# A change to a kernel

A Trainium2 kernel in raw Bass. Each change is traced through the code before it is run; then its result is given, and at the end why.

## The inputs

From the reference program:

~~~python
kernel_name = 'mk_gnn_resnorm_d4_gnn_r64_822c5d'
~~~

The reference program's inputs, by name, type and shape:

~~~text
x: float32 [100000, 64]
src: int32 [25000]
dst: int32 [25000]
edge_attr_32: float32 [25000, 32]
L0_gnn_mW1: float32 [160, 128]
L0_gnn_mb1: float32 [128]
L0_gnn_mW2: float32 [128, 64]
L0_gnn_mb2: float32 [64]
L0_gnn_uW1: float32 [128, 128]
L0_gnn_ub1: float32 [128]
L0_gnn_uW2: float32 [128, 64]
L0_gnn_ub2: float32 [64]
L1_gnn_W: float32 [64, 64]
L1_gnn_b: float32 [64]
L2_gnn_gamma: float32 [64]
L2_gnn_beta: float32 [64]
L3_gnn_W_edge: float32 [128, 64]
L3_gnn_b_edge: float32 [64]
L3_gnn_W_res: float32 [64, 64]
L3_gnn_b_res: float32 [64]
~~~

## The kernel

This version passes the check below. Parts that the changes do not touch are left out, as marked.

~~~python
def build_gnn(nc, x, src, dst, edge_attr, mW1, mb1, mW2, mb2, uW1, ub1, uW2, ub2,
              W1, b1, gamma, beta, W_edge, b_edge, W_res, b_res, out):
    import concourse.bass as bass
    from concourse import mybir
    from contextlib import ExitStack
    f32 = mybir.dt.float32
    i32 = mybir.dt.int32
    ALU = mybir.AluOpType
    ACT = mybir.ActivationFunctionType
    AX = mybir.AxisListType
    N, D = x.shape
    E, DE = edge_attr.shape
    HID = mW1.shape[1]
    P = 125
    D2 = 2 * D
    CT = 4
    CE = CT * P
    NT = E // P
    STEPS = E // (2 * CE)
    R = 8
    BLOCKS = N // (P * R)
    HALF = NT // 2
    PA = 112
    EPS = 1e-5
# ... lines 25 to 31 stand in the diff
    slot_table = nc.dram_tensor("slot_table", (N, 1), f32, kind="Internal").ap()
    same_row = nc.dram_tensor("same_row", (1, E), f32, kind="Internal").ap()
    forget_row = nc.dram_tensor("forget_row", (1, E), f32, kind="Internal").ap()
    gather_view = [t.rearrange("e (k d) -> (e k) d", k=2) for t in tables]
    ctx = ExitStack()
    with ctx:
        def sb(name, shape, dt=f32):
            return ctx.enter_context(nc.sbuf_tensor(name, shape, dt))
        def sem(name):
            return ctx.enter_context(nc.semaphore(name))
        ident = sb("ident", [128, 128])
        ones_row = sb("ones_row", [1, CE])
        ones2 = sb("ones2", [128, 2])
        center2 = sb("center2", [128, 128])
        w_upd_top = sb("w_upd_top", [128, 128])
        w_upd_bot = sb("w_upd_bot", [128, 128])
        w_upd_agg = sb("w_upd_agg", [128, 128])
        w_out_a = sb("w_out_a", [128, 128])
        w_out_b = sb("w_out_b", [128, 128])
# ... lines 51 to 54 left out
        w_gamma = sb("w_gamma", [128, 128])
        w_l2_dense = sb("w_l2_dense", [128, 128])
        w_l3 = sb("w_l3", [128, 128])
# ... lines 58 to 61 left out
        bias = [sb(f"bias_{l}", [128, 8, D]) for l in range(4)]
        bias_raw = sb("bias_raw", [128, 4, D])
        col_mb1 = sb("col_mb1", [128, 1])
        col_ub1 = sb("col_ub1", [128, 1])
# ... lines 66 to 81 left out
        dst_col = sb("dst_col", [P, NT], i32)
        src_col = sb("src_col", [P, NT], i32)
        last_col = sb("last_col", [P, NT], i32)
# ... lines 85 to 100 stand in the diff
        e_val = two("e_val", [P, CT])
        e_slot = two("e_slot", [P, CT])
        e_fix = two("e_fix", [P, CT])
        e_rows = two("e_rows", [P, CT, D2])
        e_src = two("e_src", [P, CT, D2])
        e_attr = two("e_attr", [P, CT, DE])
        e_mask = two("e_mask", [128, CE])
# ... lines 108 to 110 left out
        e_hidS = two("e_hidS", [128, CE])
        e_msg = two("e_msg", [D, CE])
        e_agg = two("e_agg", [128, CE])
# ... lines 114 to 130 stand in the diff
        ld_i = sem("ld_i")
        k_dve = sem("k_dve")
        k_flags = sem("k_flags")
        k_tr = sem("k_tr")
        k_idx = sem("k_idx")
        k_ready = sem("k_ready")
        flags_out = sem("flags_out")
        slots_clear = sem("slots_clear")
        out_done = sem("out_done")
        def pair(name):
            return [sem(f"{name}_{c}") for c in range(2)]
        slots_set = pair("slots_set")
        slot_idx = pair("slot_idx")
# ... lines 144 to 157 stand in the diff
        prod = pair("prod")
        biased = pair("biased")
        sq = pair("sq")
        summed = pair("summed")
        std = pair("std")
        inv = pair("inv")
        new = pair("new")
# ... lines 165 to 178 stand in the diff
        upd_hid = pair("upd_hid"); upd_relu = pair("upd_relu")
        src_sq = pair("src_sq"); own_sq = pair("own_sq")
        sums = pair("sums"); stat = pair("stat"); raw_std = pair("raw_std"); var_ok = pair("var_ok")
        scaled = pair("scaled"); scaled_tr = pair("scaled_tr"); scaled_T = pair("scaled_T")
# ... lines 183 to 185 left out
        def in_turn(*chains):
            live = list(chains)
            while live:
                for chain in list(live):
                    if next(chain, "end") == "end":
# ... lines 191 to 223 stand in the diff
        def stepper(eng, s, per, t):
            done = [0]
            def step(ins):
                done[0] += 1
                ins.then_inc(s, 1)
                eng.wait_ge(s, per * t + done[0])
            return step
        def rows_dma(eng, o, i, s):
            eng.dma_start(o[0:PA], i[0:PA]).then_inc(s, 16)
            eng.dma_start(o[PA:P], i[PA:P]).then_inc(s, 16)
        def dense_rows(a, n):
            return a[bass.ds(n * (P * R), P * R), :].rearrange("(p r) d -> p r d", r=R)
        def edge_cols(a, t, c):
            return a[0:1, bass.ds(t * (2 * CE) + c * CE, CE)]
        def edge_rows(a, t, c):
            return a[bass.ds(t * (2 * CE) + c * CE, CE), :].rearrange("(j p) d -> p j d", p=P)
        def tile_cols(a, t, c):
            return a[:, bass.ds(t * (2 * CT) + c * CT, CT)]
        @block.sync
        def _(sp):
# ... lines 244 to 270 left out
            ):
                sp.dma_start(o, i).then_inc(ld_w, 16)
            sp.wait_ge(k_flags, 1)
            sp.dma_start(halves(same_row[0, :], 0), same_f[:, :, :]).then_inc(flags_out, 16)
            sp.dma_start(halves(forget_row[0, :], 0), forget_f[:, :, :]).then_inc(flags_out, 16)
            sp.wait_ge(flags_out, 32)
            def load_dense(n):
# ... lines 278 to 290 stand in the diff
                else:
# ... lines 292 to 301 stand in the diff
                rows = e_new[c][:, :, :].rearrange("p (j k) d -> p j (k d)", k=2)
                rows_dma(sp, edge_rows(tables[l], t, c), rows, y.stored[c])
            def step(l, t):
                for c in range(2):
                    load(l, t, c)
                load_dense(base[l] + t)
                if not isinstance(t, int) or t > 0:
# ... lines 309 to 338 stand in the diff
            for c in range(2):
                sp.wait_ge(slots_set[c], 16 * CT * STEPS)
                sp.wait_ge(L[3].stored[c], 16 * CT * STEPS)
            sp.wait_ge(slots_clear, 16)
        @block.gpsimd
        def _(pool):
# ... lines 345 to 352 left out
                pool.memset(w[:, :], 0.0)
            for c in range(2):
                pool.memset(e_agg[c][:, :], 0.0)
# ... lines 356 to 374 stand in the diff
                    ap=e_idx[c][:, k:k + 1], axis=0)).then_inc(s, 16)
            def scatter(table, i, c, k, s):
                pool.indirect_dma_start(out=table, out_offset=bass.IndirectOffsetOnAxis(
                    ap=e_idx[c][:, k:k + 1], axis=0), in_=i, in_offset=None,
                    bounds_check=N - 1, oob_is_err=False).then_inc(s, 16)
            def layer0(t):
                for c in range(2):
# ... lines 382 to 388 stand in the diff
                    for j in range(CT):
                        scatter(slot_table, e_val[c][:, j:j + 1], c, 2 * CT + j, slots_set[c])
# ... lines 391 to 403 stand in the diff
                for c in range(2):
                    again(pool, L[3].stored[c], 16 * CT, t)
                    pool.tensor_copy(e_idx[c][:, CT:2 * CT], tile_cols(last_col, t, c)).then_inc(last_idx[c], 1)
                    pool.wait_ge(last_idx[c], t + 1)
                    pool.wait_ge(new[c], L[3].n0 + t + 1)
# ... lines 409 to 439 left out
        def _(pe):
# ... lines 441 to 447 left out
            def pair_transposes(o, rows, s):
                for q in range(CT):
                    last = pe.transpose(o[:, q * P:(q + 1) * P], rows(q), ident[0:P, 0:P])
                if s is not None:
                    last.then_inc(s, 1)
                return last
            def products(o, width, terms, s):
                for q in range(CT):
                    for k, (a, w) in enumerate(terms):
# ... lines 457 to 485 stand in the diff
                again(pe, biased[c], 1, y.n0 + t)
                pair_transposes(b0, lambda q: e_rows[c][:, q, :], None)
                pe.wait_ge(y.attr[c], 32 * t + 32)
                for q in range(CT):
                    last = pe.transpose(b1[0:DE, q * P:(q + 1) * P], e_attr[c][:, q, :], ident[0:P, 0:P])
                last.then_inc(tr[c], 1)
# ... lines 492 to 503 left out
                pe.matmul(b1[:, 0:CE], w_upd_bot[:, :], e_rowsT[c][:, :], start=True, stop=True).then_inc(upd_hid[c], 1)
# ... lines 505 to 507 left out
            def transpose_sources(y, b1, c, t, width):
                pe.wait_ge(y.got[c], 16 * CT * t + 16 * CT)
                pe.nop(nofuse=True)
                for q in range(CT):
# ... lines 512 to 522 stand in the diff
                pe.wait_ge(scanned[c], y.n0 + t + 1)
                again(pe, biased[c], 1, y.n0 + t)
                products(b0, D2, ((e_agg[c], w_l1[:, :]),), prod[c])
            def layer2(t, c):
                y, (b0, b1) = L[2], e_bank[c]
                again(pe, scaled_T[c], 1, t)
                pe.wait_ge(src_sq[c], t + 1)
                transpose_sources(y, b1, c, t, D2)
# ... lines 531 to 545 stand in the diff
                products(b0, D2, ((e_srcT[c], w_gamma[:, :]),), prod[c])
            def layer3(t, c):
# ... lines 548 to 553 left out
                pe.matmul(b1[0:D, 0:CE], w_xj[:, :], e_srcT[c][:, :], start=True, stop=True)
                pe.matmul(b0[0:D, 0:CE], w_xi[:, :], e_rowsT[c][:, :], start=True, stop=True).then_inc(vz[c], 1)
# ... lines 556 to 562 stand in the diff
            def norm(o_sq, u, var, o_std, biased, squared, summed, stded, k):
                act.wait_ge(biased, k)
                act.activation(o_sq, u, ACT.Square).then_inc(squared, 1)
# ... lines 566 to 597 stand in the diff
                                biased[c], sq[c], summed[c], std[c], y.n0 + t + 1)
            def rows_T(l, t, c):
                act.wait_ge(tr[c], L[l].n0 + t + 1)
                act.activation(e_rowsT[c][:, :], e_bank[c][0][:, 0:CE], ACT.Copy).then_inc(rowsT[c], 1)
            def layer0(t, c):
# ... lines 603 to 605 left out
                act.activation(e_hid[c][:, :], e_bank[c][0][:, 0:CE], ACT.Relu, bias=col_mb1[:, :]).then_inc(msg_relu[c], 1)
# ... lines 607 to 612 left out
                act.activation(e_hidS[c][:, :], e_bank[c][1][:, 0:CE], ACT.Relu, bias=col_ub1[:, :]).then_inc(upd_relu[c], 1)
                yield
                yield from tail(0, t, c, 2 * CT)
            def layer1(t, c):
                yield
                yield from tail(1, t, c, 2 * CT)
# ... lines 619 to 629 stand in the diff
                act.activation(e_srcT[c][:, :], e_bank[c][1][:, 0:CE], ACT.Copy).then_inc(scaled_T[c], 1)
                yield
                yield from tail(2, t, c, 2 * CT)
            def layer3(t, c):
                rows_T(3, t, c)
                yield
                act.wait_ge(z_in[c], t + 1)
# ... lines 637 to 643 stand in the diff
            dve.wait_ge(k_ident, 2)
            dve.wait_ge(ld_i, 16 * 8)
# ... lines 646 to 665 left out
            for h in range(2):
                a, b = h * D, (h + 1) * D
                center(center2[a:b, a:b], ident[a:b, a:b], a, b)
# ... lines 669 to 674 stand in the diff
                for r in range(1, 8):
                    link(dve.tensor_copy(bias[l][:, r, :], bias[l][:, 0, :]))
# ... lines 677 to 681 left out
            dve.engine_nop().then_inc(k_idx, 1)
            dve.engine_nop().then_inc(k_ready, 1)
            def norm(o_var, i_sq, o_inv, i_std, o_new, u, squared, summed, stded, inverted, normed, k):
                dve.wait_ge(squared, k)
                dve.tensor_reduce(o_var, i_sq, AX.X, ALU.add).then_inc(summed, 1)
                dve.wait_ge(stded, k)
                dve.reciprocal(o_inv, i_std).then_inc(inverted, 1)
# ... lines 689 to 730 stand in the diff
                if l == 2:
                    dve.tensor_tensor(e_u[c][:, :, :], e_bank[c][0][0:P, :].rearrange("p (r d) -> p r d", d=D),
                                      e_u[c][:, :, :], ALU.add).then_inc(biased[c], 1)
                    return
                dve.tensor_tensor(e_u[c][:, 0:width, :], e_bank[c][0][0:P, 0:width * D].rearrange("p (r d) -> p r d", d=D),
                                  bias[l][0:P, 0:width, :], ALU.add).then_inc(biased[c], 1)
            def tail(l, t, c):
                y = L[l]
                width = CT if l == 3 else 2 * CT
# ... lines 740 to 762 stand in the diff
                yield
# ... lines 764 to 808 stand in the diff
                yield
                tail(2, t, c)
            def layer3(t, c):
                dve.wait_ge(tr[c], L[3].n0 + t + 1)
# ... lines 813 to 833 stand in the diff
def kernel(**inputs):
    import numpy as _np
# ... lines 836 to 848 left out
~~~

## The check

Each version is built for the chip and then run in the instruction-level simulator with its race detector on. The run must end, and the outputs must be finite and agree with the reference within bounds. A version can fail by a data race, a semaphore race, a deadlock, NaN or inf, wrong values, a read of memory that it has not written, or a refusal by the build. The simulator fills memory that was never written with NaN and refuses most reads of bytes that still belong to an earlier tile.

## Change 1, to the kernel above

~~~diff
--- before.py
+++ after.py
@@ -25,7 +25,7 @@
     STD_EPS_INV = 1.0 / EPS
     FAR = 1048576.0
     N_LOADS = 23
-    STAT_STEPS = 18
+    STAT_STEPS = 9
     LOW = -3.0e38
     assert BLOCKS == 4 * STEPS and NT == 2 * HALF and D2 == 128 and HID == 128
     tables = [nc.dram_tensor(f"edge_rows_{l}", (E, D2), f32, kind="Internal").ap() for l in range(3)]
@@ -85,16 +85,17 @@
         source_row = sb("source_row", [P, NT], i32)
         edge2_i = sb("edge2_i", [P, NT], i32)
         edge2 = sb("edge2", [P, NT])
+        inv_n = sb("inv_n", [P, NT])
+        inv_n1 = sb("inv_n1", [P, NT])
         d_rows = sb("d_rows", [P, R * D])
-        d_rowsT = [sb(f"d_rowsT{h}", [128, CE]) for h in range(2)]
+        d_rowsT = [sb(f"d_rowsT{l}", [128, CE]) for l in range(4)]
         d_hid = [sb(f"d_hid{h}", [128, CE]) for h in range(2)]
-        d_u = [sb(f"d_u{h}", [P, R, D]) for h in range(2)]
-        d_sq = [sb(f"d_sq{h}", [P, R, D]) for h in range(2)]
-        d_x = [sb(f"d_x{l}", [P, R, D]) for l in range(3)]
-        d_out = sb("d_out", [P, R, D])
-        d_var = [sb(f"d_var{h}", [P, R]) for h in range(2)]
-        d_std = [sb(f"d_std{h}", [P, R]) for h in range(2)]
-        d_inv = [sb(f"d_inv{h}", [P, R]) for h in range(2)]
+        d_u = [sb(f"d_u{l}", [P, R, D]) for l in range(4)]
+        d_sq = [sb(f"d_sq{l}", [P, R, D]) for l in range(4)]
+        d_x = [sb(f"d_x{l}", [P, R, D]) for l in range(4)]
+        d_var = [sb(f"d_var{l}", [P, R]) for l in range(4)]
+        d_std = [sb(f"d_std{l}", [P, R]) for l in range(4)]
+        d_inv = [sb(f"d_inv{l}", [P, R]) for l in range(4)]
         def two(name, shape, dt=f32):
             return [sb(f"{name}{c}", shape, dt) for c in range(2)]
         e_idx = two("e_idx", [P, 3 * CT], i32)
@@ -114,17 +115,15 @@
         e_deg = two("e_deg", [1, CE])
         e_u = two("e_u", [P, 2 * CT, D])
         e_sq = two("e_sq", [P, 2 * CT, D])
+        e_own = two("e_own", [P, CT, D])
         e_new = two("e_new", [P, 2 * CT, D])
         e_var = two("e_var", [P, 2 * CT])
         e_std = two("e_std", [P, 2 * CT])
         e_inv = two("e_inv", [P, 2 * CT])
-        e_small = two("e_small", [P, 12, CT])
-        e_mean2 = two("e_mean2", [P, CT, 2])
-        e_rstd2 = two("e_rstd2", [P, CT, 2])
+        e_small = two("e_small", [P, 8, CT])
         bank = [ctx.enter_context(nc.psum_tensor(f"bank{i}", [128, 512], f32)) for i in range(8)]
-        d_bank = bank[0:3]
-        d_bank_b = bank[7]
-        e_bank = [bank[3:5], bank[5:7]]
+        d_bank = bank[0:4]
+        e_bank = [bank[4:6], bank[6:8]]
         k_zero = sem("k_zero")
         k_ident = sem("k_ident")
         ld_w = sem("ld_w")
@@ -144,14 +143,21 @@
         slot_got = pair("slot_got")
         slot_fix = pair("slot_fix")
         src_known = pair("src_known")
+        count_flag = pair("count_flag")
+        count_scan = pair("count_scan")
+        count_col = pair("count_col")
+        count_step = pair("count_step")
         d_load, d_hm, d_relu, d_store = [
             sem(f"dense_{n}") for n in ("loaded", "hidden", "relu", "stored")]
         d_tr, d_ev, d_mm, d_us, d_sqs, d_vs, d_sd, d_iv, d_xs = [
-            pair(f"dense_{n}") for n in ("transposed", "evacuated", "product", "biased", "squared", "summed", "std",
-                                         "inverse", "normed")]
+            [sem(f"dense_{n}{l}") if l != 1 or n not in ("transposed", "evacuated", "product") else None for l in range(4)]
+            for n in ("transposed", "evacuated", "product", "biased", "squared", "summed", "std", "inverse", "normed")]
         class Layer:
             pass
         L = [Layer() for _ in range(4)]
+        idx = pair("idx")
+        flag = pair("flag")
+        own_rows = pair("own_rows")
         tr = pair("tr")
         scanned = pair("scanned")
         rowsT = pair("rowsT")
@@ -165,14 +171,10 @@
         for l, y in enumerate(L):
             y.n0 = l * STEPS
             y.r0 = STEPS if l == 3 else 0
-            y.idx = pair(f"idx{l}")
             y.got = pair(f"got{l}")
-            y.flag = pair(f"flag{l}")
             y.stored = pair(f"stored{l}")
             if l == 0:
                 y.attr = pair("attr0")
-            else:
-                y.rows = pair(f"rows{l}")
         attr_T = pair("attr_T")
         msg_hid = pair("msg_hid"); msg_relu = pair("msg_relu")
         msg_out = pair("msg_out"); msg_sb = pair("msg_sb")
@@ -191,33 +193,24 @@
                         live.remove(chain)
         base = {0: 0, "slots": STEPS, 1: 2 * STEPS, 2: 3 * STEPS}
         def phases(eng, dense, layers, slots):
-            a, b = dense
-            def step0(t):
-                n = base[0] + t
-                if isinstance(t, int):
-                    in_turn(layers[0](t, 0), layers[0](t, 1), a(n))
-                else:
-                    in_turn(layers[0](t, 0), layers[0](t, 1), a(n), b(n - 1))
-            def step_slots(t):
-                n = base["slots"] + t
-                if slots is not None:
-                    slots(t)
-                in_turn(a(n), b(n - 1))
-            def step1(t):
-                n = base[1] + t
-                in_turn(layers[1](t, 0), layers[1](t, 1), a(n), b(n - 1))
-            def step2(t):
-                n = base[2] + t
-                in_turn(layers[2](t, 0), layers[2](t, 1), a(n), b(n - 1))
-            def step3(t):
-                if isinstance(t, int):
-                    in_turn(layers[3](t, 0), layers[3](t, 1), b(BLOCKS - 1))
-                else:
-                    in_turn(layers[3](t, 0), layers[3](t, 1))
-            for step in (step0, step_slots, step1, step2, step3):
-                step(0)
-                with eng.Fori(1, STEPS) as t:
-                    step(t)
+            def dense_at(n):
+                return [dense[l](n - l) for l in range(4) if not isinstance(n, int) or 0 <= n - l < BLOCKS]
+            def run(first, peeled, step):
+                for t in range(peeled):
+                    step(first, t)
+                with eng.Fori(peeled, STEPS) as t:
+                    step(first, t)
+            def layer_step(l):
+                def step(first, t):
+                    in_turn(layers[l](t, 0), layers[l](t, 1), *(dense_at(first + t) if l < 3 or isinstance(t, int) else ()))
+                return step
+            def slots_step(first, t):
+                in_turn(slots(t, 0), slots(t, 1), *dense_at(first + t))
+            run(base[0], 3, layer_step(0))
+            run(base["slots"], 1, slots_step)
+            run(base[1], 1, layer_step(1))
+            run(base[2], 1, layer_step(2))
+            run(BLOCKS, 3, layer_step(3))
         def again(eng, s, per, t):
             if not isinstance(t, int) or t > 0:
                 eng.wait_ge(s, per * t)
@@ -278,13 +271,13 @@
                 again(sp, d_tr[0], 1, n)
                 rows_dma(sp, d_rows[:, :].rearrange("p (r d) -> p r d", r=R), dense_rows(x, n), d_load)
             def store_dense(n):
-                sp.wait_ge(d_xs[1], 2 * n + 2)
-                rows_dma(sp, dense_rows(out, n), d_out, d_store)
+                sp.wait_ge(d_xs[3], n + 1)
+                rows_dma(sp, dense_rows(out, n), d_x[3], d_store)
             def load(l, t, c):
                 y = L[l]
                 again(sp, scanned[c], 1, y.n0 + t)
-                flag = forget_row if l == 3 else same_row
-                sp.dma_start(e_mask[c][:, :], edge_cols(flag, t, c)[0, :].partition_broadcast(128)).then_inc(y.flag[c], 16)
+                flags = forget_row if l == 3 else same_row
+                sp.dma_start(e_mask[c][:, :], edge_cols(flags, t, c)[0, :].partition_broadcast(128)).then_inc(flag[c], 16)
                 if l == 0:
                     again(sp, tr[c], 1, t)
                     rows_dma(sp, e_attr[c], edge_rows(edge_attr, t, c), y.attr[c])
@@ -292,10 +285,10 @@
                     if l == 1:
                         again(sp, biased[c], 1, y.n0 + t)
                     elif l == 2:
-                        again(sp, scaled[c], 1, t)
+                        again(sp, scaled_tr[c], 1, t)
                     else:
                         again(sp, tr[c], 1, y.n0 + t)
-                    rows_dma(sp, e_rows[c], edge_rows(tables[l - 1], t, c), y.rows[c])
+                    rows_dma(sp, e_rows[c], edge_rows(tables[l - 1], t, c), own_rows[c])
             def store(l, t, c):
                 y = L[l]
                 sp.wait_ge(new[c], y.n0 + t + 1)
@@ -309,30 +302,38 @@
                     for c in range(2):
                         store(l, t - 1, c)
                 if l > 0 or not isinstance(t, int):
-                    store_dense(base[l] + t - 2)
+                    store_dense(base[l] + t - 4)
             def after_layer(l):
                 for c in range(2):
                     store(l, STEPS - 1, c)
                 for c in range(2):
                     sp.wait_ge(L[l].stored[c], 32 * STEPS)
-            step(0, 0)
-            step(0, 1)
-            with sp.Fori(2, STEPS) as t:
+            def slots_step(t):
+                for c in range(2):
+                    again(sp, count_scan[c], 1, t)
+                    sp.dma_start(e_mask[c][0:1, :], edge_cols(same_row, t, c)).then_inc(count_flag[c], 16)
+                load_dense(base["slots"] + t)
+                store_dense(base["slots"] + t - 4)
+            for t in range(4):
+                step(0, t)
+            with sp.Fori(4, STEPS) as t:
                 step(0, t)
             after_layer(0)
-            with sp.Fori(0, STEPS) as t:
-                load_dense(base["slots"] + t)
-                store_dense(base["slots"] + t - 2)
+            slots_step(0)
+            with sp.Fori(1, STEPS) as t:
+                slots_step(t)
+            for c in range(2):
+                sp.wait_ge(count_scan[c], STEPS)
             for l in (1, 2):
                 step(l, 0)
                 with sp.Fori(1, STEPS) as t:
                     step(l, t)
                 after_layer(l)
-            for c in range(2):
-                load(3, 0, c)
-            store_dense(BLOCKS - 2)
-            store_dense(BLOCKS - 1)
-            with sp.Fori(1, STEPS) as t:
+            for t in range(4):
+                for c in range(2):
+                    load(3, t, c)
+                store_dense(BLOCKS - 4 + t)
+            with sp.Fori(4, STEPS) as t:
                 for c in range(2):
                     load(3, t, c)
             sp.wait_ge(d_store, 32 * BLOCKS)
@@ -356,19 +357,17 @@
                 pool.memset(e_srcT[c][:, :], 0.0)
                 pool.memset(e_hid[c][:, :], 0.0)
                 pool.memset(e_deg[c][:, :], 0.0)
-                pool.memset(e_mean2[c][:, :, :], 0.0)
-                pool.memset(e_rstd2[c][:, :, :], STD_EPS_INV)
             pool.memset(ident[:, :], 0.0).then_inc(k_zero, 1)
             pool.iota(edge2_i[:, :], pattern=[[2 * P, NT]], base=0, channel_multiplier=2).then_inc(k_ident, 1)
             pool.wait_ge(k_zero, 1)
             pool.affine_select(out=ident[:, :], in_=ident[:, :], compare_op=ALU.not_equal, fill=1.0, base=0,
                                pattern=[[-1, 128]], channel_multiplier=1).then_inc(k_ident, 1)
             pool.wait_ge(k_idx, 1)
-            def copy_idx(c, t, s, parts):
+            def copy_idx(c, t, s, n, parts):
                 for k, table in enumerate(parts):
                     last = pool.tensor_copy(e_idx[c][:, k * CT:(k + 1) * CT], tile_cols(table, t, c))
                 last.then_inc(s, 1)
-                pool.wait_ge(s, t + 1)
+                pool.wait_ge(s, n + 1)
                 pool.nop(nofuse=True)
             def gather(o, table, c, k, s):
                 pool.indirect_dma_start(out=o, out_offset=None, in_=table, in_offset=bass.IndirectOffsetOnAxis(
@@ -382,7 +381,7 @@
                     again(pool, tr[c], 1, t)
                     again(pool, slots_set[c], 16 * CT, t)
                     pool.tensor_copy(e_val[c][:, :], tile_cols(edge2, t, c))
-                    copy_idx(c, t, L[0].idx[c], (dst_col, src_col, last_col))
+                    copy_idx(c, t, idx[c], t, (dst_col, src_col, last_col))
                     for j in range(CT):
                         gather(e_rows[c][:, j, 0:D], x, c, j, L[0].got[c])
                         gather(e_rows[c][:, j, D:D2], x, c, CT + j, L[0].got[c])
@@ -391,13 +390,13 @@
             def slots(t):
                 for c in range(2):
                     again(pool, src_known[c], 1, t)
-                    copy_idx(c, t, slot_idx[c], (src_col,))
+                    copy_idx(c, t, slot_idx[c], t, (src_col,))
                     for j in range(CT):
                         gather(e_slot[c][:, j:j + 1], slot_table, c, j, slot_got[c])
             def sources(l, t):
                 for c in range(2):
                     again(pool, tr[c], 1, L[l].n0 + t)
-                    copy_idx(c, t, L[l].idx[c], (source_row,))
+                    copy_idx(c, t, idx[c], L[l].n0 + t, (source_row,))
                     for j in range(CT):
                         gather(e_src[c][:, j, 0:D], gather_view[l - 1], c, j, L[l].got[c])
             def results(t):
@@ -457,29 +456,40 @@
                         last = pe.matmul(o[0:P, q * width:(q + 1) * width], a[:, q * P:(q + 1) * P], w,
                                          start=k == 0, stop=k == len(terms) - 1)
                 last.then_inc(s, 1)
-            def dense_a(n):
-                b = d_bank
+            def dense0(n):
+                b0, b1 = d_bank[0:2]
                 pe.wait_ge(d_load, 32 * n + 32)
-                again(pe, d_us[0], 2, n)
-                pair_transposes(b[0], lambda q: d_rows[:, q * D2:(q + 1) * D2], d_tr[0])
+                again(pe, d_relu, 1, n)
+                pair_transposes(b1, lambda q: d_rows[:, q * D2:(q + 1) * D2], d_tr[0])
                 yield
                 pe.wait_ge(d_ev[0], n + 1)
-                pe.matmul(b[1][:, 0:CE], w_upd_top[:, :], d_rowsT[0][:, :], start=True, stop=True)
-                pe.matmul(b[2][:, 0:CE], w_upd_bot[:, :], d_rowsT[0][:, :], start=True, stop=True).then_inc(d_hm, 1)
+                again(pe, d_us[0], 1, n)
+                pe.matmul(b0[:, 0:CE], w_upd_top[:, :], d_rowsT[0][:, :], start=True, stop=True)
+                pe.matmul(b1[:, 0:CE], w_upd_bot[:, :], d_rowsT[0][:, :], start=True, stop=True).then_inc(d_hm, 1)
                 yield
                 pe.wait_ge(d_relu, n + 1)
-                products(b[0], D2, ((d_hid[0], w_out_a[:, :]), (d_hid[1], w_out_b[:, :]), (d_rowsT[0], center2[:, :])), d_mm[0])
-            def dense_b(n):
-                for k, w in ((1, w_l2_dense), (2, w_l3)):
-                    pe.wait_ge(*((d_xs[0], 2 * n + 2) if k == 1 else (d_xs[1], 2 * n + 1)))
-                    if k == 1:
-                        again(pe, d_us[1], 2, n)
-                    pair_transposes(d_bank_b, lambda q: d_x[k][:, 2 * q:2 * q + 2, :].rearrange("p r d -> p (r d)"), d_tr[1])
-                    yield
-                    pe.wait_ge(d_ev[1], 2 * n + k)
-                    products(d_bank_b, D2, ((d_rowsT[1], w[:, :]),), d_mm[1])
-                    yield
-                    yield
+                products(b0, D2, ((d_hid[0], w_out_a[:, :]), (d_hid[1], w_out_b[:, :]), (d_rowsT[0], center2[:, :])), d_mm[0])
+            def dense1(n):
+                yield
+            def dense_linear(n, l, w):
+                pe.wait_ge(d_xs[l - 1], n + 1)
+                again(pe, d_us[l], 1, n)
+                pair_transposes(d_bank[l], lambda q: d_x[l - 1][:, 2 * q:2 * q + 2, :].rearrange("p r d -> p (r d)"), d_tr[l])
+                yield
+                pe.wait_ge(d_ev[l], n + 1)
+                products(d_bank[l], D2, ((d_rowsT[l], w[:, :]),), d_mm[l])
+            def dense2(n):
+                return dense_linear(n, 2, w_l2_dense)
+            def dense3(n):
+                return dense_linear(n, 3, w_l3)
+            def counts(t, c):
+                yield
+                pe.wait_ge(count_scan[c], t + 1)
+                again(pe, count_step[c], 4, t)
+                for q in range(CT):
+                    last = pe.matmul(e_bank[c][1][0:P, q:q + 1], e_deg[c][0:1, q * P:(q + 1) * P],
+                                     ones_row[0:1, 0:1], start=True, stop=True)
+                last.then_inc(count_col[c], 1)
             def layer0(t, c):
                 y, (b0, b1) = L[0], e_bank[c]
                 pe.wait_ge(y.got[c], 32 * CT * t + 32 * CT)
@@ -512,11 +522,13 @@
                     last = pe.transpose(b1[0:width, q * P:(q + 1) * P], e_src[c][:, q, 0:width], ident[0:P, 0:P])
                 last.then_inc(tr[c], 1)
             def transpose_rows(y, b0, c, t):
-                pe.wait_ge(y.rows[c], 32 * t + 32)
+                pe.wait_ge(own_rows[c], 32 * (y.n0 - STEPS + t) + 32)
                 again(pe, biased[c], 1, y.n0 + t)
                 pair_transposes(b0, lambda q: e_rows[c][:, q, :], None)
             def layer1(t, c):
                 y, (b0, b1) = L[1], e_bank[c]
+                if isinstance(t, int):
+                    pe.wait_ge(count_step[c], 4 * STEPS)
                 again(pe, scanned[c], 1, y.n0 + t)
                 transpose_sources(y, b1, c, t, D)
                 yield
@@ -531,15 +543,12 @@
                 yield
                 pe.wait_ge(scanned[c], y.n0 + t + 1)
                 for q in range(CT):
-                    pe.matmul(b1[0:P, 2 * q:2 * q + 2], e_agg[c][:, q * P:(q + 1) * P], ones2[:, :], start=True, stop=True)
-                for q in range(CT):
-                    last = pe.matmul(b1[0:P, 2 * CT + q:2 * CT + q + 1], e_deg[c][0:1, q * P:(q + 1) * P],
-                                     ones_row[0:1, 0:1], start=True, stop=True)
+                    last = pe.matmul(b1[0:P, 2 * q:2 * q + 2], e_agg[c][:, q * P:(q + 1) * P], ones2[:, :], start=True, stop=True)
                 last.then_inc(sums[c], 1)
                 yield
                 yield
                 pe.wait_ge(scaled[c], t + 1)
-                pair_transposes(b1, lambda q: e_sq[c][:, 2 * q:2 * q + 2, :].rearrange("p r d -> p (r d)"), scaled_tr[c])
+                pair_transposes(b1, lambda q: e_rows[c][:, q, :], scaled_tr[c])
                 yield
                 pe.wait_ge(scaled_T[c], t + 1)
                 again(pe, biased[c], 1, y.n0 + t)
@@ -556,7 +565,7 @@
                 yield
                 pe.wait_ge(z_relu[c], t + 1)
                 products(b0, D, ((e_rowsT[c], w_l3[:, 0:D]), (e_hid[c], center2[:, 0:D])), prod[c])
-            phases(pe, (dense_a, dense_b), (layer0, layer1, layer2, layer3), None)
+            phases(pe, (dense0, dense1, dense2, dense3), (layer0, layer1, layer2, layer3), counts)
         @block.scalar
         def _(act):
             act.wait_ge(k_ready, 1)
@@ -566,32 +575,34 @@
                 yield
                 act.wait_ge(summed, k)
                 act.activation(o_std, var, ACT.Sqrt, bias=col_eps[0:P, :], scale=1.0 / D).then_inc(stded, 1)
-            def norm_d(h, n, k):
-                return norm(d_sq[h][:, :, :], d_u[h][:, :, :], d_var[h][:, :], d_std[h][:, :],
-                            d_us[h], d_sqs[h], d_vs[h], d_sd[h], 2 * n + k)
-            def evacuate(b, h, k):
-                act.wait_ge(d_tr[h], k)
-                act.activation(d_rowsT[h][:, :], b[:, 0:CE], ACT.Copy).then_inc(d_ev[h], 1)
-            def dense_a(n):
-                again(act, d_mm[0], 1, n)
-                evacuate(d_bank[0], 0, n + 1)
+            def dense_norm(l, n):
+                return norm(d_sq[l][:, :, :], d_u[l][:, :, :], d_var[l][:, :], d_std[l][:, :],
+                            d_us[l], d_sqs[l], d_vs[l], d_sd[l], n + 1)
+            def evacuate(b, l, n):
+                again(act, d_mm[l], 1, n)
+                act.wait_ge(d_tr[l], n + 1)
+                act.activation(d_rowsT[l][:, :], b[:, 0:CE], ACT.Copy).then_inc(d_ev[l], 1)
+            def dense0(n):
+                evacuate(d_bank[1], 0, n)
                 yield
                 act.wait_ge(d_hm, n + 1)
                 for h in range(2):
-                    last = act.activation(d_hid[h][:, :], d_bank[1 + h][:, 0:CE], ACT.Relu, bias=col_ub1[:, :])
+                    last = act.activation(d_hid[h][:, :], d_bank[h][:, 0:CE], ACT.Relu, bias=col_ub1[:, :])
                 last.then_inc(d_relu, 1)
                 yield
-                yield from norm_d(0, n, 1)
-                yield from norm_d(0, n, 2)
-            def dense_b(n):
-                again(act, d_mm[1], 2, n)
-                evacuate(d_bank_b, 1, 2 * n + 1)
-                yield
-                yield from norm_d(1, n, 1)
-                yield
-                evacuate(d_bank_b, 1, 2 * n + 2)
-                yield
-                yield from norm_d(1, n, 2)
+                yield from dense_norm(0, n)
+            def dense1(n):
+                yield from dense_norm(1, n)
+            def dense2(n):
+                evacuate(d_bank[2], 2, n)
+                yield
+                yield from dense_norm(2, n)
+            def dense3(n):
+                evacuate(d_bank[3], 3, n)
+                yield
+                yield from dense_norm(3, n)
+            def counts(t, c):
+                yield
             def tail(l, t, c, width):
                 y = L[l]
                 yield from norm(e_sq[c][:, 0:width, :], e_u[c][:, 0:width, :], e_var[c][:, 0:width], e_std[c][:, 0:width],
@@ -619,11 +630,11 @@
             def layer2(t, c):
                 act.wait_ge(L[2].got[c], 16 * CT * t + 16 * CT)
                 act.activation(e_src[c][:, :, D:D2], e_src[c][:, :, 0:D], ACT.Square).then_inc(src_sq[c], 1)
-                act.wait_ge(L[2].rows[c], 32 * t + 32)
-                act.activation(e_u[c][:, 0:CT, :], e_rows[c][:, :, 0:D], ACT.Square).then_inc(own_sq[c], 1)
+                act.wait_ge(own_rows[c], 32 * (L[2].n0 - STEPS + t) + 32)
+                act.activation(e_own[c][:, :, :], e_rows[c][:, :, 0:D], ACT.Square).then_inc(own_sq[c], 1)
                 yield
                 act.wait_ge(var_ok[c], t + 1)
-                act.activation(e_small[c][:, 10, :], e_small[c][:, 6, :], ACT.Sqrt).then_inc(raw_std[c], 1)
+                act.activation(e_small[c][:, 7, :], e_small[c][:, 6, :], ACT.Sqrt).then_inc(raw_std[c], 1)
                 yield
                 yield
                 act.wait_ge(scaled_tr[c], t + 1)
@@ -637,7 +648,7 @@
                 act.activation(e_hid[c][0:D, :], e_msg[c][:, :], ACT.Relu, bias=col_be[:, :]).then_inc(z_relu[c], 1)
                 yield
                 yield from tail(3, t, c, CT)
-            phases(act, (dense_a, dense_b), (layer0, layer1, layer2, layer3), None)
+            phases(act, (dense0, dense1, dense2, dense3), (layer0, layer1, layer2, layer3), counts)
         @block.vector
         def _(dve):
             link = stepper(dve, k_dve, 0, 0)
@@ -669,6 +680,8 @@
                 link(dve.tensor_tensor(w_raw[a:b, 3, :], w_raw[a:b, 2, :], ident[a:b, a:b], ALU.add))
                 center(w_l3[a:b, a:b], w_raw[a:b, 3, :], a, b)
                 link(dve.tensor_scalar(w_gamma[a:b, a:b], center2[a:b, a:b], col_gamma[a:b, :], None, ALU.mult))
+                if h == 1:
+                    link(dve.tensor_scalar(w_gamma[a:b, a:b], w_gamma[a:b, a:b], STD_EPS_INV, None, ALU.mult))
                 link(dve.tensor_scalar(w_l2_dense[a:b, a:b], center2[a:b, a:b], row_mean[a:b, 2:3], None, ALU.mult))
             for l in range(4):
                 center(bias[l][:, 0, :], bias_raw[:, l, :], 0, 128)
@@ -689,42 +702,44 @@
                 dve.wait_ge(inverted, k)
                 width = u.shape[1]
                 dve.tensor_tensor(o_new, u, o_inv.unsqueeze(2).to_broadcast([P, width, D]), ALU.mult).then_inc(normed, 1)
-            def norm_d(h, n, k, o_new):
-                norm(d_var[h][:, :], d_sq[h][:, :, :], d_inv[h][:, :], d_std[h][:, :], o_new, d_u[h][:, :, :],
-                     d_sqs[h], d_vs[h], d_sd[h], d_iv[h], d_xs[h], 2 * n + k)
-            def add_bias(h, a, l):
-                dve.tensor_tensor(d_u[h][:, :, :], a, bias[l][0:P, :, :], ALU.add).then_inc(d_us[h], 1)
-            def from_psum(b, h, k, l):
-                dve.wait_ge(d_mm[h], k)
-                add_bias(h, b[0:P, :].rearrange("p (r d) -> p r d", d=D), l)
-            def dense_a(n):
-                yield
-                yield
-                from_psum(d_bank[0], 0, n + 1, 0)
-                yield
-                norm_d(0, n, 1, d_x[0][:, :, :])
-                dve.wait_ge(d_xs[0], 2 * n + 1)
-                add_bias(0, d_x[0][:, :, :], 1)
-                yield
-                again(dve, d_tr[1], 2, n)
-                norm_d(0, n, 2, d_x[1][:, :, :])
-            def dense_b(n):
-                yield
-                from_psum(d_bank_b, 1, 2 * n + 1, 2)
-                yield
-                norm_d(1, n, 1, d_x[2][:, :, :])
-                yield
-                yield
-                from_psum(d_bank_b, 1, 2 * n + 2, 3)
+            def dense_norm(l, n):
+                norm(d_var[l][:, :], d_sq[l][:, :, :], d_inv[l][:, :], d_std[l][:, :], d_x[l][:, :, :], d_u[l][:, :, :],
+                     d_sqs[l], d_vs[l], d_sd[l], d_iv[l], d_xs[l], n + 1)
+            def from_psum(b, l, n):
+                dve.wait_ge(d_mm[l], n + 1)
+                dve.tensor_tensor(d_u[l][:, :, :], b[0:P, :].rearrange("p (r d) -> p r d", d=D),
+                                  bias[l][0:P, :, :], ALU.add).then_inc(d_us[l], 1)
+            def dense0(n):
+                yield
+                yield
+                from_psum(d_bank[0], 0, n)
+                yield
+                again(dve, d_us[1], 1, n)
+                dense_norm(0, n)
+            def dense1(n):
+                dve.wait_ge(d_xs[0], n + 1)
+                dve.tensor_tensor(d_u[1][:, :, :], d_x[0][:, :, :], bias[1][0:P, :, :], ALU.add).then_inc(d_us[1], 1)
+                yield
+                again(dve, d_tr[2], 1, n)
+                dense_norm(1, n)
+            def dense2(n):
+                yield
+                from_psum(d_bank[2], 2, n)
+                yield
+                again(dve, d_tr[3], 1, n)
+                dense_norm(2, n)
+            def dense3(n):
+                yield
+                from_psum(d_bank[3], 3, n)
                 yield
                 again(dve, d_store, 32, n)
-                norm_d(1, n, 2, d_out[:, :, :])
+                dense_norm(3, n)
             def bias_rows(l, t, c):
                 y = L[l]
                 width = CT if l == 3 else 2 * CT
                 dve.wait_ge(prod[c], y.n0 + t + 1)
                 if l == 1:
-                    dve.wait_ge(y.rows[c], 32 * t + 32)
+                    dve.wait_ge(own_rows[c], 32 * (y.n0 - STEPS + t) + 32)
                     dve.tensor_tensor(e_u[c][:, :, :], e_bank[c][0][0:P, :].rearrange("p (r d) -> p r d", d=D),
                                       e_rows[c][:, :, :].rearrange("p q (k d) -> p (q k) d", k=2), ALU.add).then_inc(biased[c], 1)
                     return
@@ -740,23 +755,22 @@
                 again(dve, y.stored[c], 16 * CT if l == 3 else 32, t)
                 norm(e_var[c][:, 0:width], e_sq[c][:, 0:width, :], e_inv[c][:, 0:width], e_std[c][:, 0:width],
                      e_new[c][:, 0:width, :], e_u[c][:, 0:width, :], sq[c], summed[c], std[c], inv[c], new[c], y.n0 + t + 1)
-            def scan(l, t, c, o, i, before, rows, op0, op1, last):
+            def scan(l, t, c, o, i, before, rows, op0, op1):
                 y = L[l]
-                dve.wait_ge(y.flag[c], 16 * t + 16)
+                dve.wait_ge(flag[c], 16 * (y.n0 + t) + 16)
                 if c == 1:
                     dve.wait_ge(scanned[0], y.n0 + t + 1)
                 else:
                     again(dve, scanned[1], 1, y.n0 + t)
-                ins = dve.tensor_tensor_scan(o[0:rows, :], e_mask[c][0:rows, :], i, before[0:rows, CE - 1:CE], op0, op1)
-                if last:
-                    ins.then_inc(scanned[c], 1)
+                dve.tensor_tensor_scan(o[0:rows, :], e_mask[c][0:rows, :], i, before[0:rows, CE - 1:CE],
+                                       op0, op1).then_inc(scanned[c], 1)
             def layer0(t, c):
                 dve.wait_ge(tr[c], L[0].n0 + t + 1)
                 dve.tensor_copy(e_srcT[c][0:DE, :], e_bank[c][1][0:DE, 0:CE]).then_inc(attr_T[c], 1)
                 yield
                 yield
                 dve.wait_ge(msg_sb[c], t + 1)
-                scan(0, t, c, e_agg[c], e_msg[c][:, :], e_agg[1 - c], D, ALU.mult, ALU.add, True)
+                scan(0, t, c, e_agg[c], e_msg[c][:, :], e_agg[1 - c], D, ALU.mult, ALU.add)
                 yield
                 yield
                 bias_rows(0, t, c)
@@ -764,45 +778,37 @@
                 tail(0, t, c)
             def layer1(t, c):
                 dve.wait_ge(tr[c], L[1].n0 + t + 1)
-                scan(1, t, c, e_agg[c], e_bank[c][1][0:D, 0:CE], e_agg[1 - c], D, ALU.mult, ALU.add, True)
+                scan(1, t, c, e_agg[c], e_bank[c][1][0:D, 0:CE], e_agg[1 - c], D, ALU.mult, ALU.add)
                 yield
                 bias_rows(1, t, c)
                 yield
                 tail(1, t, c)
             def layer2(t, c):
                 dve.wait_ge(tr[c], L[2].n0 + t + 1)
-                scan(2, t, c, e_deg[c], ones_row[:, :], e_deg[1 - c], 1, ALU.mult, ALU.add, False)
-                scan(2, t, c, e_agg[c], e_bank[c][1][:, 0:CE], e_agg[1 - c], D2, ALU.mult, ALU.add, True)
-                yield
-                m = e_small[c]
+                scan(2, t, c, e_agg[c], e_bank[c][1][:, 0:CE], e_agg[1 - c], D2, ALU.mult, ALU.add)
+                yield
+                own, own2, s1, s2, mean, prod1, var, dev = [e_small[c][:, k, :] for k in range(8)]
                 step = stepper(dve, stat[c], STAT_STEPS, t)
-                step(dve.tensor_reduce(m[:, 8, :], e_rows[c][:, :, 0:D], AX.X, ALU.add))
+                step(dve.tensor_reduce(own, e_rows[c][:, :, 0:D], AX.X, ALU.add))
                 dve.wait_ge(own_sq[c], t + 1)
-                step(dve.tensor_reduce(m[:, 9, :], e_u[c][:, 0:CT, :], AX.X, ALU.add))
+                step(dve.tensor_reduce(own2, e_own[c][:, :, :], AX.X, ALU.add))
                 dve.wait_ge(sums[c], t + 1)
                 got = e_bank[c][1][0:P, 0:2 * CT].rearrange("p (q k) -> p q k", k=2)
-                step(dve.tensor_tensor(m[:, 2, :], got[:, :, 0], m[:, 8, :], ALU.add))
-                step(dve.tensor_tensor(m[:, 3, :], got[:, :, 1], m[:, 9, :], ALU.add))
-                step(dve.tensor_scalar(m[:, 0, :], e_bank[c][1][0:P, 2 * CT:3 * CT], float(D), float(D), ALU.mult, ALU.add))
-                step(dve.reciprocal(m[:, 1, :], m[:, 0, :]))
-                step(dve.tensor_tensor(m[:, 4, :], m[:, 2, :], m[:, 1, :], ALU.mult))
-                step(dve.tensor_copy(e_mean2[c][:, :, 0], m[:, 4, :]))
-                step(dve.tensor_tensor(m[:, 5, :], m[:, 0, :], m[:, 4, :], ALU.mult))
-                step(dve.tensor_tensor(m[:, 5, :], m[:, 5, :], m[:, 4, :], ALU.mult))
-                step(dve.tensor_tensor(m[:, 6, :], m[:, 3, :], m[:, 5, :], ALU.subtract))
-                step(dve.tensor_scalar(m[:, 7, :], m[:, 0, :], -1.0, None, ALU.add))
-                step(dve.reciprocal(m[:, 7, :], m[:, 7, :]))
-                step(dve.tensor_tensor(m[:, 6, :], m[:, 6, :], m[:, 7, :], ALU.mult))
-                dve.tensor_scalar(m[:, 6, :], m[:, 6, :], 0.0, None, ALU.max).then_inc(var_ok[c], 1)
-                yield
+                dve.tensor_tensor(s2, got[:, :, 1], own2, ALU.add)
+                step(dve.tensor_tensor(s1, got[:, :, 0], own, ALU.add))
+                step(dve.tensor_tensor(mean, s1, tile_cols(inv_n, t, c), ALU.mult))
+                step(dve.tensor_tensor(prod1, s1, mean, ALU.mult))
+                step(dve.tensor_tensor(var, s2, prod1, ALU.subtract))
+                dve.scalar_tensor_tensor(var, var, 0.0, tile_cols(inv_n1, t, c), ALU.max, ALU.mult).then_inc(var_ok[c], 1)
+                dve.tensor_tensor(e_u[c][:, :, :], e_rows[c][:, :, :].rearrange("p q (k d) -> p (q k) d", k=2),
+                                  bias[2][0:P, :, :], ALU.add)
+                yield
+                wide = lambda a: a.unsqueeze(2).to_broadcast([P, CT, D])
+                step(dve.tensor_tensor(e_rows[c][:, :, 0:D], e_rows[c][:, :, 0:D], wide(mean), ALU.subtract))
                 dve.wait_ge(raw_std[c], t + 1)
-                step(dve.tensor_scalar(m[:, 10, :], m[:, 10, :], EPS, None, ALU.add))
-                step(dve.reciprocal(e_rstd2[c][:, :, 0], m[:, 10, :]))
-                rows = e_rows[c][:, :, :].rearrange("p q (k d) -> p (q k) d", k=2)
-                wide = lambda a: a[:, :, :].rearrange("p q k -> p (q k)").unsqueeze(2).to_broadcast([P, 2 * CT, D])
-                step(dve.tensor_tensor(e_u[c][:, :, :], rows, bias[2][0:P, :, :], ALU.add))
-                step(dve.tensor_tensor(e_sq[c][:, :, :], rows, wide(e_mean2[c]), ALU.subtract))
-                dve.tensor_tensor(e_sq[c][:, :, :], e_sq[c][:, :, :], wide(e_rstd2[c]), ALU.mult).then_inc(scaled[c], 1)
+                step(dve.tensor_scalar(dev, dev, EPS, None, ALU.add))
+                step(dve.reciprocal(dev, dev))
+                dve.tensor_tensor(e_rows[c][:, :, 0:D], e_rows[c][:, :, 0:D], wide(dev), ALU.mult).then_inc(scaled[c], 1)
                 yield
                 yield
                 bias_rows(2, t, c)
@@ -813,21 +819,36 @@
                 dve.tensor_copy(e_srcT[c][0:D, :], e_bank[c][1][0:D, 0:CE]).then_inc(srcT3[c], 1)
                 yield
                 dve.wait_ge(vz[c], t + 1)
-                scan(3, t, c, e_agg[c], e_bank[c][1][0:D, 0:CE], e_agg[1 - c], D, ALU.add, ALU.max, True)
+                scan(3, t, c, e_agg[c], e_bank[c][1][0:D, 0:CE], e_agg[1 - c], D, ALU.add, ALU.max)
                 dve.wait_ge(scanned[c], L[3].n0 + t + 1)
                 dve.tensor_tensor(e_msg[c][:, :], e_bank[c][0][0:D, 0:CE], e_agg[c][0:D, :], ALU.add).then_inc(z_in[c], 1)
                 yield
                 bias_rows(3, t, c)
                 yield
                 tail(3, t, c)
-            def know_sources(t):
-                for c in range(2):
-                    dve.wait_ge(slot_got[c], 16 * CT * t + 16 * CT)
-                    step = stepper(dve, slot_fix[c], 2, t)
-                    step(dve.tensor_scalar(e_fix[c][:, :], tile_cols(edge2, t, c), 2.0, None, ALU.add))
-                    step(dve.scalar_tensor_tensor(e_fix[c][:, :], e_slot[c][:, :], 0.0, e_fix[c][:, :], ALU.is_lt, ALU.mult))
-                    dve.tensor_tensor(tile_cols(source_row, t, c), e_slot[c][:, :], e_fix[c][:, :], ALU.add).then_inc(src_known[c], 1)
-            phases(dve, (dense_a, dense_b), (layer0, layer1, layer2, layer3), know_sources)
+            def counts(t, c):
+                dve.wait_ge(count_flag[c], 16 * t + 16)
+                if c == 1:
+                    dve.wait_ge(count_scan[0], t + 1)
+                else:
+                    again(dve, count_scan[1], 1, t)
+                again(dve, count_col[c], 1, t)
+                dve.tensor_tensor_scan(e_deg[c][:, :], e_mask[c][0:1, :], ones_row[:, :], e_deg[1 - c][:, CE - 1:CE],
+                                       ALU.mult, ALU.add).then_inc(count_scan[c], 1)
+                yield
+                dve.wait_ge(slot_got[c], 16 * CT * t + 16 * CT)
+                step = stepper(dve, slot_fix[c], 2, t)
+                step(dve.tensor_scalar(e_fix[c][:, :], tile_cols(edge2, t, c), 2.0, None, ALU.add))
+                step(dve.scalar_tensor_tensor(e_fix[c][:, :], e_slot[c][:, :], 0.0, e_fix[c][:, :], ALU.is_lt, ALU.mult))
+                dve.tensor_tensor(tile_cols(source_row, t, c), e_slot[c][:, :], e_fix[c][:, :], ALU.add).then_inc(src_known[c], 1)
+                dve.wait_ge(count_col[c], t + 1)
+                n, n1 = e_small[c][:, 0, :], e_small[c][:, 1, :]
+                step = stepper(dve, count_step[c], 4, t)
+                step(dve.tensor_scalar(n, e_bank[c][1][0:P, 0:CT], float(D), float(D), ALU.mult, ALU.add))
+                step(dve.tensor_scalar(n1, n, -1.0, None, ALU.add))
+                step(dve.reciprocal(tile_cols(inv_n, t, c), n))
+                step(dve.reciprocal(tile_cols(inv_n1, t, c), n1))
+            phases(dve, (dense0, dense1, dense2, dense3), (layer0, layer1, layer2, layer3), counts)
 _INS = ['x', 'src', 'dst', 'edge_attr_32', 'L0_gnn_mW1', 'L0_gnn_mb1', 'L0_gnn_mW2', 'L0_gnn_mb2', 'L0_gnn_uW1',
         'L0_gnn_ub1', 'L0_gnn_uW2', 'L0_gnn_ub2', 'L1_gnn_W', 'L1_gnn_b', 'L2_gnn_gamma', 'L2_gnn_beta',
         'L3_gnn_W_edge', 'L3_gnn_b_edge', 'L3_gnn_W_res', 'L3_gnn_b_res']
~~~

### Trace

1. Hunks in order.
   - `STAT_STEPS` goes from 18 to 9.
   - SBUF: `inv_n`, `inv_n1` and `e_own` are new, the dense buffers become one per layer, `d_out` becomes `d_x[3]`, `e_mean2`/`e_rstd2` go, and `e_small` has 8 rows.
   - PSUM: `d_bank` is banks 0-3, `e_bank` is 4-5 and 6-7.
   - Semaphores: per-layer dense ones, four `count_*` pairs, and `idx`, `flag`, `own_rows` shared over layers.
   - `phases` runs four dense stages skewed by one step, and the slots phase gets chains.
   - SP stores block n-4, and slots load `e_mask[c][0:1]`.
   - Pool drops two memsets and adds count `n` to `copy_idx`.
   - PE, ACT and DVE get `dense0..3` and `counts`, and PE's and DVE's layer 2 gets shorter. `w_gamma`'s lower block gains `STD_EPS_INV`.

2. Dense coverage. `dense_at(n)` runs stage l on block n-l. Layer 0 peels t=0,1,2: stage 0; then 0,1; then 0,1,2. The loop starts at 3, so stage 3 gets block 0. At BLOCKS, BLOCKS+1 and BLOCKS+2 the filter leaves stages 1-3, 2-3 and 3. Every stage sees every block once. SP skips stores for t<4, then stores base+t-4; slots begins at STEPS-4, layer 2 ends at BLOCKS-5, and the tail stores BLOCKS-4 to BLOCKS-1. `32 * BLOCKS` is met.

3. Can SP and the stages block each other? `dense3` on block n runs in step n+3 and waits for `d_store` at 32n, the store of block n-1. SP issues that store in its step n+3, after that step's loads. It needs `d_xs[3]` at n, from step n+2. At `after_layer(0)` the last store wanted by step STEPS-1 is block STEPS-5, issued at t=STEPS-1 before that wait. In layer 3, SP's t=3 store of BLOCKS-1 needs engine step 2, whose loads are issued. No cycle here.

4. Round order inside a step.
   - `dense0`: round 1 PE transpose to ACT evacuate; 2 matmuls to Relu; 3 products to DVE bias to Square; 4 norm.
   - `dense1`: 1 DVE add to Square; 2 norm.
   - `dense2` and `dense3`: 1 transpose and evacuate; 2 products, bias, Square; 3 norm.

   Cross waits look back: `d_tr[2]` and `d_tr[3]` come from round 1 and are wanted in rounds 2 and 3; `d_xs[l - 1]` comes from the previous step. DVE's `dense1` norm in round 2 needs ACT's Sqrt of the same chain, and ACT has it before `dense2`'s Square. The order agrees on all three engines.

5. Dense PSUM. The transpose into bank 1 follows `again(pe, d_relu, 1, n)`, so ACT has read banks 0 and 1. The matmuls follow `d_ev[0]` (bank 1 read) and `d_us[0]` at n (bank 0 read). Products into bank 0 follow `d_relu` n+1. Banks 2 and 3 use `d_us[l]`, then `d_ev[l]`. The Trainium skill has two engines on one bank and quadrant raise an error; each such pair here is closed by a wait.

6. Dense SBUF. `d_rowsT[l]` is rewritten after `d_mm[l]` n. `d_x[0]` is read by `dense1` in round 1 and overwritten by `dense0` in round 4, after `again(dve, d_us[1], 1, n)`. `d_x[1]` and `d_x[2]` wait for the transposes. `d_x[3]` waits for its store. The `None` semaphores of stage 1 are never indexed: it does no transpose.

7. The counts. `e_mask[c][0:1]` at t=0 follows `after_layer(0)`, past all layer-0 scans; later loads wait `count_scan`. Scan c=0 at t waits `count_scan[1]` >= t, c=1 waits `count_scan[0]` >= t+1, so the carry is ordered. Rewriting `e_deg[c]` waits `count_col` >= t. PE writes bank b1 columns 0-3 after `count_step` at 4t, and DVE makes exactly four steps. Layer 1's first transpose into b1 waits `4 * STEPS`. At slots t=0, layer 0's last Relu of b1 should be covered by PE's wait on `upd_relu` before its products; that line is left out. SP waits `count_scan` at STEPS before layer 1's mask loads.

8. Shared semaphores: can a wait meet the wrong increment? `flag` expects 16(n0+t)+16; the next DMA needs `scanned`, whose scan has waited. `own_rows` counts from n0-STEPS, 32 per load: layer 1 t=0 wants 32, layer 2 t=0 wants 32·STEPS+32. The next load follows `biased`, `scaled_tr` or `tr`; in layer 2 `scaled_tr` lies behind `own_sq`, which waited. `idx` runs n0+t+1 on Pool alone, provided layer 3's unprinted caller uses `sources`.

9. Layer 2 steps: own, own2, s1, mean, prod1, var make six; the subtract, the add of EPS and the reciprocal make nine. `s2` has no increment, but later DVE instructions are waited for before `var` reads it, and VectorE is a strict FIFO. Indices 0-7 fit `e_small`, and the four-step counts at rows 0 and 1 end earlier on the same engine.

10. `e_rows` is now rewritten in place. ACT's Square of it precedes `own_sq`, awaited in round 2. The new `e_u` sum reads it in round 2, and waited steps follow before round 3. PE transposes after `scaled`, and SP's reload waits `scaled_tr`. `e_own` is rewritten only after a reload, thus after the reduction that read it. `bias_rows` reads `e_u` in round 5.

11. Does DVE's first reduction see loaded rows? `step(dve.tensor_reduce(own, e_rows[c][:, :, 0:D], ...))` precedes the `own_sq` wait. For c=0, the scan of c=1 depends on `src_sq[1]`, which ACT issues after its wait on `own_rows[0]`. For c=1 no printed semaphore wait covers it directly. The nearest link is that `sums[0]` follows PE's `d_load` wait, for a load queued behind those rows on SP; the skill makes that a completion order only for the SDMA engines that the later load uses, and which these are was not worked out here. The read and its predecessors keep their place across the edit, so this stays as residual risk, unproved.

12. Arithmetic. n = D·deg + D; `inv_n` and `inv_n1` are reciprocals of n and n-1; var = max(s2 - s1·mean, 0)·inv_n1, the old formula. The right half formerly had mean 0 and factor 1/EPS; it now stays raw and `w_gamma`'s lower diagonal block carries 1/EPS, linear through the product. The old unit scale is applied once.

13. Legality and space. `scalar_tensor_tensor` takes its operands in the order of the `e_fix` line. The PSUM reads have one PSUM input each. SBUF grows by roughly 15 KB per partition; the full total cannot be formed. PSUM remains eight banks. Semaphores grow by 7 net (33-18 dense, +8 count, -16 layer).

14. Weighing: no cycle, miscounted wait or changed value was found. The riskiest new access is the in-place `e_rows` write, closed by `own_sq` before and `scaled_tr` after. Step 11 is the remaining doubt, and a race there would be the likeliest failure. The forecast is a pass.

Verdict before the run: it passes the check (chance of passing: 84 in 100).

### Result

The version deadlocked.

~~~text
DeadlockException: Deadlock detected!
simulate(): machine quiescent with 10 timeline(s) still parked — deadlock:
  Core 0: PL waits for SP, SP waits for DVE, DVE waits for PL.
  The program has branches, so an instruction said to be still to come may never run.
  Core 0: PL is stuck at I-1249 (TensorCopy, kernel.py:405): dense_stored (Sem133) is 3168 and must be >= 3200. SP I-622 (DMACopy, kernel.py:225) would add 16, but comes 6 instructions after I-612, where SP is stuck; 1 more instruction would add to it.
  Core 0: SP is stuck at I-612 (DMACopy, kernel.py:280): scanned_0 (Sem175) is 77 and must be >= 78. DVE I-4440 (TensorScalarPtr, kernel.py:765) would add 1, but comes 11 instructions after I-4420, where DVE is stuck; 1 more instruction would add to it.
  Core 0: DVE is stuck at I-4420 (EventSemaphore, just before kernel.py:699): stored3_0 (Sem209) is 0 and must be >= 64. PL I-1255 (DMACopy, kernel.py:376) would add 16, but comes 3 instructions after I-1249, where PL is stuck; 11 more instructions would add to it.
  Core 0: PE is stuck at I-2523 (EventSemaphore, just before kernel.py:522): got3_0 (Sem207) is 128 and must be >= 192. PL I-1302 (DMACop
~~~

## Trying a fix

The quoted numbers give STEPS = 25 and BLOCKS = 100. Pool needs dense_stored 3200 = 32 * BLOCKS but has 3168: block 99 is unstored. That wait's line is not printed; it likely guards scatters into `out`. SP stands in `load(3, 3, 0)` wanting scanned_0 78, before its store of block 99. DVE's layer-3 tail at t=1 wants stored3_0 64, Pool's first results. The tail of the message, in PE's part, is cut. `run(BLOCKS, 3, layer_step(3))` puts `dense3` of block 99 in step 2, behind that tail, so moving SP's store alone cannot help. Before the change the last dense block ended in step 0. The drain must end before step 1, and SP must store all four blocks before `load(3, 1, c)`.

~~~diff
--- before.py
+++ after.py
@@ -204,4 +204,7 @@
                 def step(first, t):
                     in_turn(layers[l](t, 0), layers[l](t, 1), *(dense_at(first + t) if l < 3 or isinstance(t, int) else ()))
+                    if l == 3 and isinstance(t, int):
+                        for n in (BLOCKS + 1, BLOCKS + 2):
+                            in_turn(*dense_at(n))
                 return step
             def slots_step(first, t):
@@ -211,5 +214,5 @@
             run(base[1], 1, layer_step(1))
             run(base[2], 1, layer_step(2))
-            run(BLOCKS, 3, layer_step(3))
+            run(BLOCKS, 1, layer_step(3))
         def again(eng, s, per, t):
             if not isinstance(t, int) or t > 0:
@@ -330,9 +333,9 @@
                     step(l, t)
                 after_layer(l)
-            for t in range(4):
-                for c in range(2):
-                    load(3, t, c)
-                store_dense(BLOCKS - 4 + t)
-            with sp.Fori(4, STEPS) as t:
+            for c in range(2):
+                load(3, 0, c)
+            for n in range(BLOCKS - 4, BLOCKS):
+                store_dense(n)
+            with sp.Fori(1, STEPS) as t:
                 for c in range(2):
                     load(3, t, c)
~~~

Blocks 97, 98 and 99 now finish in step 0 and the two dense rounds after it. None of these waits for Pool's results, and SP's four stores need only those blocks and block 96. Thus `d_store` reaches 3200 before DVE's tail at t=1 asks for `stored`. Stage coverage and store order are unchanged, and no buffer or semaphore is added. The remaining risk is a race or wrong value in layer 3 that the deadlock hid; a pass is likely. Chance of passing: 85 in 100.

The patched version failed with a data race.

~~~text
RaceCondition: Single-core race (core 0)
WRITE(d_u3) without proper synchronization with prior op READ(d_u3) which is DVE instruction #3548, but this WRITE is only synchronized with DVE instructions through #3547.
Prior Instruction I-4236 : DVE TensorTensor wait:S[dense_inverse3]>=99 out=[dt.float32@d_x3_set:[[512, 125], [1, 512]]] in=[dt.float32@d_u3_set:[[512, 125], [1, 512]], dt.float32@d_inv3_set:[[8, 125], [1, 8], [0, 64]]] op=AluOpType.mult  update:S[dense_normed3]++1
Current Instruction I-4238 : DVE TensorTensor wait:S[dense_product3]>=100 out=[dt.float32@d_u3_set:[[512, 125], [1, 512]]] in=[dt.float32@bank3_set:[[512, 125], [1, 512]], dt.float32@bias_3_set:[[512, 125], [1, 512]]] op=AluOpType.add  update:S[dense_biased3]++1
~~~

### A second try, on top of the first

The first fault is gone: block 99 (dense_product3 100) reaches `dense3`'s bias add, past the old deadlock, and a race the first patch opened now shows. With the drain rounds back to back, DVE runs `dense3` of block 98's norm, whose last multiply reads `d_u[3]`, and next `from_psum` of block 99, which overwrites `d_u[3]`. Its only wait is `d_mm[3]` at 100; PE's products depend on nothing later than `d_us[3]` at 99, so the multiply, DVE #3548, is not known finished, only #3547. Earlier steps put other waited DVE work between the two. The repair is a wait for `d_xs[l]` at n, which that multiply raises, in `from_psum`, so stages 0, 2 and 3 all carry it. `dense1` already waits for a later `d_xs[0]`.

~~~diff
--- before.py
+++ after.py
@@ -711,4 +711,5 @@
             def from_psum(b, l, n):
                 dve.wait_ge(d_mm[l], n + 1)
+                again(dve, d_xs[l], 1, n)
                 dve.tensor_tensor(d_u[l][:, :, :], b[0:P, :].rearrange("p (r d) -> p r d", d=D),
                                   bias[l][0:P, :, :], ALU.add).then_inc(d_us[l], 1)
~~~

Each stage's norm of block n-1 comes earlier in DVE's own order, so `d_xs[l]` reaches n without help from a later instruction and the wait cannot close a cycle. It also orders the later rewrite of `d_inv[3]`. `d_sq`, `d_var`, `d_std` and `d_x[3]` were already closed by the norm's waits and `d_store`. The remaining risk is a fault in layer 3's loop that neither run reached; a pass is likely. Chance of passing: 84 in 100.

The patched version passed the check.

The run confirms both patches together, though not on a chip. Together they cure both faults and give up the overlap of the last two dense rounds with layer-3 trips 1 and 2. The new wait's need was shown for stage 3 only.

- "must store all four blocks before `load(3, 1, c)`": before `load(3, 2, 0)` suffices.
- "The drain must end before step 1": before the layer-3 tails of step 1 suffices.
- "`d_store` reaches 3200 before DVE's tail at t=1 asks for `stored`": the two are not ordered in time; the stores need nothing that stands behind that wait.
- "The first fault is gone": the second run stopped in the drain, before DVE's tail at t=1, so only the last run shows it.
- "nothing later than `d_us[3]` at 99": PE waits `d_xs[2]` at 100.

The purpose of Pool's `dense_stored` wait was guessed, since its line is left out.

## Why change 1 failed

The rule comes from the code and the message: an engine stopped at a wait reaches none of its later increments until that wait is met. Before the change `b(BLOCKS - 1)` in trip 0 kept the last dense block clear of that wait. A chip would hang too, since these are the program's own semaphores; the Trainium skill's page on debugging hangs lists unsatisfiable semaphore waits as a cause.

The second rule is the race detector's: between two compute instructions on DVE, program order alone does not close a write after a read. No run shows whether a chip would go wrong there.

The trace in hindsight. Step 3 went wrong. It closed with "SP's t=3 store of BLOCKS-1 needs engine step 2, whose loads are issued. No cycle here.", taking issued loads to mean that DVE would get through trip 1 and reach `dense3` in trip 2. It also passed over the two loads that precede that store on SP at t=3. No step followed `again(dve, y.stored[c], 16 * CT if l == 3 else 32, t)` at l=3, t=1.

Pool's wait for the dense stores is not printed, but the printed lines hint at it. There are only three `tables`, so layer 3's results probably go to `out`, which the dense stores also write, and would then have to follow those stores. The first kernel kept both final stores before `sp.Fori(1, STEPS)`.

Step 2's "`32 * BLOCKS` is met" counted stores without asking whether the last is reached, and step 14's "no cycle" falls with it. Step 11's doubt about the first `e_rows` reduction is not shown to be a fault by any run, the patched version's included.

To carry over. When pipeline stages are drained inside a later phase's loop, take the first trip that waits for that phase's results, and check that every drain step and store those results depend on can finish without passing that wait on any engine. Where the drain is moved, check again which buffers its closer rounds reuse.
